# A change to a kernel

A Trainium2 kernel in raw Bass. Each change is traced through the code before it is run; then its result is given, and at the end why.

## The inputs

From the reference program:

~~~python
kernel_name = 'mk_gnn_preln_d1_gnn_r8_d8cb73'
_drawn_inputs = setup_inputs
def setup_inputs(seed: int=0):
    np.random.seed(seed)
    _w = jnp.asarray
    def _rec_inputs():
        import jax
        import jax.numpy as jnp
        _gk = jax.random.key(seed)
        x = -0.0001006 + 1 * jax.random.normal(jax.random.fold_in(_gk, 1), (12500, 48), jnp.float32)
        src = jax.random.randint(jax.random.fold_in(_gk, 2), (400000,), 0, 12500, jnp.int32)
        dst = jnp.minimum((12500 * jax.random.uniform(jax.random.fold_in(_gk, 3), (400000,)) ** 2.0).astype(jnp.int32), 99999)
        _o = jnp.argsort(dst, stable=True)
        src = src[_o]
        dst = dst[_o]
        edge_attr_32 = 0.000189758 + 1.00013 * jax.random.normal(jax.random.fold_in(_gk, 11), (400000, 32), jnp.float32)
        return (x, src, dst, edge_attr_32)
    x, src, dst, edge_attr_32 = _rec_inputs()
    def _L0_gnn_setup():
        import jax, jax.numpy as jnp
        import numpy as np
        N_NODES = 12500
        key = jax.random.key(seed)
        k1, k2, k3, k4, k5, k6 = jax.random.split(key, 6)
        node_dim, edge_dim, hidden = (48, 32, 128)
        E = 200000
        x = jax.random.normal(k1, (N_NODES, node_dim), dtype=jnp.float32)
        edge_index = jax.random.randint(k2, (2, E), 0, N_NODES, dtype=jnp.int64)
        edge_attr = jax.random.normal(k3, (E, edge_dim), dtype=jnp.float32)
        in_dim = 2 * node_dim + edge_dim
        s1 = 1.0 / np.sqrt(in_dim)
        s2 = 1.0 / np.sqrt(hidden)
        W1 = jax.random.uniform(k4, (in_dim, hidden), minval=-s1, maxval=s1, dtype=jnp.float32)
        b1 = jax.random.uniform(k5, (hidden,), minval=-s1, maxval=s1, dtype=jnp.float32)
        W2 = jax.random.uniform(k6, (hidden, node_dim), minval=-s2, maxval=s2, dtype=jnp.float32)
        b2 = jnp.zeros((node_dim,), dtype=jnp.float32)
        return {'x': x, 'edge_index': edge_index, 'edge_attr': edge_attr, 'W1': W1, 'b1': b1, 'W2': W2, 'b2': b2}
    _L0_gnn_all = _L0_gnn_setup()
    _L0_gnn_in = {k: v for k, v in _L0_gnn_all.items() if k in ('W1', 'b1', 'W2', 'b2')}
    del _L0_gnn_all
    return {'x': x, 'src': src, 'dst': dst, 'edge_attr_32': edge_attr_32, 'L0_gnn_W1': _L0_gnn_in['W1'], 'L0_gnn_b1': _L0_gnn_in['b1'], 'L0_gnn_W2': _L0_gnn_in['W2'], 'L0_gnn_b2': _L0_gnn_in['b2']}
def setup_inputs(seed=0):
    import zlib
    import numpy as np
    out = dict(_drawn_inputs(seed))
    spreads = {'L0_gnn_b2': (0.0, 0.1)}
    factors = {}
    for name, (base, spread) in spreads.items():
        noise = np.random.default_rng([zlib.crc32(name.encode()), seed]).standard_normal(out[name].shape)
        drawn = base * np.exp(spread * noise) if base else spread * noise
        out[name] = jnp.asarray(drawn.astype(out[name].dtype))
    for name, factor in factors.items():
        out[name] = (out[name] * factor).astype(out[name].dtype)
    return out
~~~

## The kernel

This version passes the check below. Parts that the changes do not touch are left out, as marked.

~~~python
from contextlib import ExitStack
import concourse.bass as bass
from concourse import mybir
F32 = mybir.dt.float32
I32 = mybir.dt.int32
F32R = mybir.dt.float32r
ALU = mybir.AluOpType
ACT = mybir.ActivationFunctionType
AX = mybir.AxisListType
ds = bass.ds
P = 128
BANK = 512
TILES = 4
SLOTS = 4
WIN = 48
EPS = 1e-5
PAD_NODE = 64
PERIOD = 8
# ... lines 19 to 26 left out
HT_SLOTS = 4
EARLY = 16
# ... lines 29 to 34 stand in the diff
ROUND_TILES = sum(STEP_TILES)
LEAD_TILES = LEAD // ROUND * ROUND_TILES
# ... lines 37 to 39 left out
EXTRA = 2
# ... lines 41 to 44 left out
def gnn(nc, x_rows, x_main, x_last, x_t, src_t, src_p, dst_t, dst_n, edge_t, w1, b1, w2, b2, out_t):
    feat, n_nodes = x_t.shape
    edge_feat, edge_cols = edge_t.shape
    hidden = w1.shape[1]
# ... lines 49 to 54 left out
    items = cycles - 1
    fetched = LEAD + cycles * PERIOD + EXTRA
# ... lines 57 to 68 left out
    e_row = 64
# ... lines 70 to 84 left out
    a_table = nc.dram_tensor("a_table", [padded, hidden], F32).ap()
    b_table = nc.dram_tensor("b_table", [padded, hidden], F32).ap()
# ... lines 87 to 90 left out
    with ctx:
        def sb(name, shape, dt=F32):
            return ctx.enter_context(nc.sbuf_tensor(name, shape, dt))
        def sem(name):
            return ctx.enter_context(nc.semaphore(name))
# ... lines 96 to 99 left out
        gath = sb("gath", [P, SLOTS, TILES, hidden])
        lhs = sb("lhs", [k_rows, SLOTS, e_cols])
# ... lines 102 to 110 stand in the diff
        h_tab = sb("h_tab", [P, BLOCKS * PARTS, words], F32R)
        early_c = sb("early_c", [P, EARLY_C, feat])
# ... lines 113 to 116 left out
        rhs_p = sb("rhs_p", [P, hidden])
# ... lines 118 to 123 left out
        stat = sb("stat", [P, 5, chunk_tiles])
        ident_r = sb("ident_r", [P, P], F32R)
# ... lines 126 to 133 stand in the diff
        iota_part = sb("iota_part", [P, 1])
        base_f = sb("base_f", [1, groups])
# ... lines 136 to 141 left out
        gen_idx = sb("gen_idx", [P, 2], I32)
        gen_dst = sb("gen_dst", [P, 2])
# ... lines 144 to 149 stand in the diff
        win_at = 2 * half_stage
        slot_cols = [STEP_TILES[u % ROUND] * P for u in range(SLOTS)]
        slot_at = [win_at + sum(slot_cols[0:u]) for u in range(SLOTS)]
        dst_bc = [nodes[e_row:e_row + WIN, slot_at[u]:slot_at[u] + slot_cols[u]] for u in range(SLOTS)]
        first_at = win_at + sum(slot_cols)
        first_node = nodes[e_row:e_row + WIN, first_at:first_at + groups]
# ... lines 156 to 159 left out
        gath_cols = gath[:].rearrange("p s t h -> p (s t h)")
        early_b = gath_cols[:, SLOTS * e_cols - EARLY_B * feat:SLOTS * e_cols].rearrange("p (t f) -> p t f", f=feat)
        assert EARLY_B * feat <= e_cols
        pack_low = (key_sb[:, 0:2, :].rearrange("p a c -> p (a c)")[:, 0:chunk_tiles * whole],
                    onehot[:].rearrange("p s t w -> p (s t w)")[:, 0:chunk_tiles * whole])
# ... lines 165 to 198 left out
        gen_z = gath[:, 0, 0, :]
        gen_b = gath[:, 1, 0, :]
        gen_a = gath[:, 2, 0, :]
        gen_zt = gath[:, 3, 0, :]
        ps = ctx.enter_context(nc.psum_tensor("ps", [P, 8, BANK], F32))
# ... lines 204 to 213 stand in the diff
        iota_ps = ps[:, 7, 0:WIN]
        key_iota_ps = ps[:, 7, WIN:WIN + BLOCKS]
# ... lines 216 to 219 left out
        w_in, we_in, w2_in = sem("w_in"), sem("we_in"), sem("w2_in")
        dst_in, dst_nat_in, src_in = sem("dst_in"), sem("dst_nat_in"), sem("src_in")
        dst_float, dst_row_stored = sem("dst_float"), sem("dst_row_stored")
# ... lines 223 to 229 stand in the diff
        stat_step, var_ready, std_ready, rstd_ready = sem("stat_step"), sem("var_ready"), sem("std_ready"), sem("rstd_ready")
# ... lines 231 to 239 left out
        summed, sums_copied, b2_ready = sem("summed"), sem("sums_copied"), sem("b2_ready")
        folded, out_added = sem("folded"), sem("out_added")
# ... lines 242 to 244 left out
        g_prod, g_msg, g_hot, g_sum, g_acc = sem("g_prod"), sem("g_msg"), sem("g_hot"), sem("g_sum"), sem("g_acc")
# ... lines 246 to 260 left out
        waited = sem("waited")
# ... lines 262 to 312 left out
        def p_group(c, it):
            return EARLY + LEAD + PERIOD + (c + it) * (PERIOD + 1)
        def place_p(c, it):
            return 2 * c + 1 + 2 * it if c < EARLY else c + EARLY + it
        def place_e(c, it):
            return 2 * c + 2 * it
        block = ctx.enter_context(nc.Block())
        @block.sync
        def _(sp):
# ... lines 322 to 336 left out
            for s in range(SLOTS):
                sp.dma_start(rhs[e_row:k_rows, s, :], w1[2 * feat:2 * feat + edge_feat, :]).then_inc(we_in, 16)
# ... lines 339 to 346 stand in the diff
                    sp.wait_ge(z_ready, s - SLOTS + 1)
                cols = step_tiles(k) * P
                sp.dma_start(dst_bc[u], dst_flat[:, ds(tile_of(k, it) * P, cols)].partition_broadcast(WIN)
                             ).then_inc(dst_loaded[u], 16)
                sp.dma_start(lhs[e_row:k_rows, u, 0:cols], edge_t[:, ds(tile_of(k, it) * P, cols)]).then_inc(loaded[u], 16)
            def load_key(c, it, first=False):
# ... lines 353 to 355 left out
                sp.dma_start(p_key, key_flat[:, ds(n * e_cols, e_cols)].partition_broadcast(P)).then_inc(p_key_in, 16)
            for c in range(chunks):
# ... lines 358 to 360 left out
                if c == 3:
                    sp.wait_ge(base_stored, 16)
                    sp.dma_start(base_bc, base_row.partition_broadcast(P)).then_inc(base_spread, 16)
# ... lines 364 to 372 left out
                if c == 5:
                    sp.dma_start(out_sb[:, win_at:bc_at], x_t[:, win_at:bc_at]).then_inc(xt_in, 16)
# ... lines 375 to 384 left out
            def load_a(k, it):
                g, u = group_of(k, it), k % SLOTS
                base = sp.value_load(base_i[0:1, ds(g, 1)], min_val=0, max_val=n_nodes - WIN)
                sp.dma_start(rhs[0:WIN, u, :], a_table[ds(base, WIN), :]).then_inc(loaded[u], 16)
            def store_front(k):
                part = slice(k * front_piece, (k + 1) * front_piece)
                if k == 0:
                    sp.wait_ge(settled_ready, 1)
                    sp.wait_ge(out_added, fetched - late)
                    sp.wait_ge(p_out_added, place_p(items - 1, 0))
                front_settled = sp.value_load(settled[0:1, 0:1], min_val=0, max_val=1)
                with sp.If(front_settled > 0):
                    sp.dma_start(out_t[:, part], out_sb[:, part]).then_inc(out_stored, 16)
                with sp.Else():
                    sp.nop()
            def load_tail(g, tile, place, first=False):
                if not first:
                    sp.wait_ge(p_z_ready, place)
                sp.dma_start(p_dst_bc, dst_flat[:, ds(tile * P, e_cols)].partition_broadcast(WIN)).then_inc(p_dst_in, 16)
                sp.dma_start(p_lhs[feat:e_row, :], edge_t[0:edge_feat // 2, ds(tile * P, e_cols)]).then_inc(p_loaded, 16)
# ... lines 405 to 407 left out
                sp.dma_start(rhs_p[e_row:e_row + WIN, :], a_table[ds(base, WIN), :]).then_inc(p_loaded, 16)
# ... lines 409 to 445 left out
            with sp.If(outside > 0):
                sp.wait_ge(out_added, fetched)
                sp.wait_ge(p_out_added, items + EARLY)
                def load_tile(t):
                    sp.dma_start(gen_idx[:, 0:1], src_t[:, ds(t, 1)], allow_slow_non_contiguous=True).then_inc(g_idx_in, 16)
                    sp.dma_start(gen_idx[:, 1:2], dst_t[:, ds(t, 1)], allow_slow_non_contiguous=True).then_inc(g_idx_in, 16)
                    sp.dma_start(lhs[e_row:k_rows, 1, 0:P], edge_t[:, ds(t * P, P)]).then_inc(g_e_in, 16)
                load_tile(0)
                with sp.Fori(1, true_tiles) as t:
                    sp.wait_ge(g_acc, t * rounds)
                    sp.sem_inc(waited)
                    load_tile(t)
                sp.wait_ge(g_acc, true_tiles * rounds)
            with sp.Else():
                sp.wait_ge(out_added, fetched)
                sp.wait_ge(p_out_added, items + EARLY)
            sp.dma_start(out_t[:, front:n_nodes], out_sb[:, front:n_nodes]).then_inc(out_stored, 16)
            front_settled = sp.value_load(settled[0:1, 0:1], min_val=0, max_val=1)
            with sp.If(front_settled < 1):
                for k in range(pieces):
                    part = slice(k * front_piece, (k + 1) * front_piece)
                    sp.dma_start(out_t[:, part], out_sb[:, part]).then_inc(out_stored, 16)
# ... lines 468 to 471 left out
        def _(pool):
# ... lines 473 to 494 left out
            def gather_group(k, it):
                s, u = it * PERIOD + k, k % SLOTS
                pool.wait_ge(idx_ready, s + 1)
                pool.sem_inc(waited)
# ... lines 499 to 517 left out
            with pool.If(outside > 0):
                pool.wait_ge(summed, fetched)
                with pool.Fori(0, true_tiles) as t:
                    pool.wait_ge(g_idx_in, 32 * (t + 1))
                    pool.sem_inc(waited)
# ... lines 523 to 529 left out
        def _(act):
# ... lines 531 to 533 left out
            def keep_hi(c):
# ... lines 535 to 537 left out
                nc.scalar.copy(h_pair[:, c % 2, :, 0:feat], x_sb[:, c * chunk_tiles:(c + 1) * chunk_tiles, :]).then_inc(hi_ready, 1)
# ... lines 539 to 546 left out
            def take_ht(n):
# ... lines 548 to 550 left out
                nc.scalar.copy(h_t[0:2 * feat, n % HT_SLOTS, :], ps_ht[:, n % 2, :]).then_inc(ht_ready, 1)
# ... lines 552 to 559 left out
            act.wait_ge(ident_ready, 1)
            nc.scalar.copy(ident_r[:], ident[:]).then_inc(ident_copied, 1)
            root(0)
            act.wait_ge(w_in, 80)
            nc.scalar.copy(w_ab[:, 0, :, :], w_raw[:]).then_inc(w_hi_ready, 1)
            keep_hi(0)
            take_ht(0)
            for c in range(chunks):
                for u in range(units):
# ... lines 569 to 577 left out
                    if c == chunks - 1 and u == 0:
                        act.wait_ge(src_in, 32)
                        for s in range(SLOTS):
                            nc.scalar.copy(idx[:, s, 0:step_tiles(s)], src_sb[:, ds(tile_of(s, 0), step_tiles(s))]
                                           ).then_inc(idx_ready, 1)
            act.wait_ge(iota_ready, 4)
            nc.scalar.copy(iota_ps, iota_gen[:, 0:WIN]).then_inc(iota_copied, 1)
            nc.scalar.copy(key_iota_ps, key_iota[:]).then_inc(iota_copied, 1)
            act.wait_ge(w2_in, 32)
# ... lines 587 to 591 left out
            act.wait_ge(rel_ready, kinds)
            act.wait_ge(first_ready, 1)
            def take_idx(k, it):
                s, u, n = it * PERIOD + k, k % SLOTS, step_tiles(k)
                act.wait_ge(summed, s - SLOTS + 1)
                nc.scalar.copy(idx[:, u, 0:n], src_sb[:, ds(tile_of(k, it), n)]).then_inc(idx_ready, 1)
# ... lines 598 to 619 stand in the diff
                act.wait_ge(p_run_done, n * runs + r + 1)
                act.wait_ge(p_mask_ready, n + 1)
                if q == 0 and (t >= 2 or c):
                    act.wait_ge(p_h_ready, n * TILES + t - 1)
                act.sem_inc(waited)
                for j in range(RUN_PARTS[q]):
                    at_j = RUN_PARTS[0] * q + j
                    m = nc.scalar.activation(p_sel[:, t % 2, :, at_j], ps_run[:, q, j * words:(j + 1) * words], ACT.Copy,
                                             scale=p_mask[:, at_j, t:t + 1])
                m.then_inc(p_picked, 1)
            def keep_tail_h(place):
                act.wait_ge(p_dst_hot_t, place + 1)
                act.wait_ge(p_turned, place + 1)
                nc.scalar.copy(p_lhs[0:feat, :], ps_p[0:feat, :]).then_inc(p_lhs_ready, 1)
            def keep_early(c, it):
                if c:
                    act.wait_ge(p_turned, place_e(c - 1, it) + 1)
                else:
                    act.wait_ge(early_ready, 3)
                nc.scalar.copy(early_now[:], early_h[:, ds(it * TILES + c * TILES, TILES), :]).then_inc(early_kept, 1)
            def rectify_tail(place, first=False):
                if not first:
                    act.wait_ge(p_folded, place)
                act.sem_inc(waited)
                nc.scalar.activation(p_b2_deg[e_row:e_row + WIN, :], b2_bc[e_row:e_row + WIN, :], ACT.Copy,
                                     scale=p_deg[e_row:e_row + WIN, :]).then_inc(p_b2_ready, 1)
                act.wait_ge(p_z_ready, place + 1)
                nc.scalar.activation(p_r, ps_p.rearrange("p (t h) -> p t h", t=TILES), ACT.Relu).then_inc(p_r_ready, 1)
            def cycle(c, it, first=False, final=False):
                for j in range(PERIOD + EXTRA if final else PERIOD):
# ... lines 650 to 654 left out
                        rectify(k - 3, it)
                    if j == 0 and not first:
# ... lines 657 to 668 stand in the diff
                        rectify_tail(place_e(c - 1, it), c == 1)
                    if j == 4 and not first:
                        keep_tail_h(place_p(c - 1, it))
# ... lines 672 to 679 left out
                    if j == 6 and not first:
                        rectify_tail(place_p(c - 1, it))
# ... lines 682 to 690 left out
            act.dma_start(out_sb[:, bc_at:n_nodes], x_t[:, bc_at:n_nodes]).then_inc(xt_in, 16)
# ... lines 692 to 698 left out
                cycle(EARLY + 2, it)
            cycle(cycles - 1, 0, final=True)
# ... lines 701 to 710 stand in the diff
                with act.Fori(0, true_tiles) as t:
# ... lines 712 to 714 left out
                    nc.scalar.copy(gen_zt, ps[:, 1, 0:P]).then_inc(g_rt, 1)
# ... lines 716 to 718 left out
        def _(dve):
            def stats(c, between=None, aside=None):
                xc = x_sb[:, c * chunk_tiles:(c + 1) * chunk_tiles, :]
                nc.vector.tensor_reduce(stat[:, 0, :], xc, AX.X, ALU.add).then_inc(stat_step, 1)
# ... lines 723 to 725 left out
                nc.vector.scalar_tensor_tensor(
                    xc, stat[:, 0, :].unsqueeze(2).to_broadcast([P, chunk_tiles, feat]), -1.0 / feat, xc,
                    ALU.mult, ALU.add).then_inc(stat_step, 1)
# ... lines 729 to 732 left out
                nc.vector.tensor_reduce(stat[:, 1, :], sq, AX.X, ALU.add).then_inc(stat_step, 1)
# ... lines 734 to 776 left out
            def early_stats(q):
# ... lines 778 to 781 left out
                nc.vector.tensor_reduce(early_stat[:, 0, part], xc, AX.X, ALU.add).then_inc(early_step, 1)
                dve.wait_ge(early_step, 4 * q + 1)
                nc.vector.scalar_tensor_tensor(
                    xc, early_stat[:, 0, part].unsqueeze(2).to_broadcast([P, count, feat]), -1.0 / feat, xc,
                    ALU.mult, ALU.add).then_inc(early_step, 1)
# ... lines 787 to 789 left out
                nc.vector.tensor_reduce(early_stat[:, 1, part], sq, AX.X, ALU.add).then_inc(early_step, 1)
                dve.wait_ge(early_step, 4 * q + 4)
                nc.vector.tensor_scalar(early_stat[:, 2, part], early_stat[:, 1, part], 1.0 / feat, EPS, ALU.mult, ALU.add
# ... lines 793 to 795 left out
            nc.vector.memset(lhs[0:e_row, :, :], 0.0).then_inc(ones_ready, 1)
# ... lines 797 to 801 left out
                                    ).then_inc(w_lo_ready, 1)
# ... lines 803 to 815 stand in the diff
            dve.wait_ge(x_rest, 16)
            dve.wait_ge(x_tail, 16)
            def find_bases():
                dve.wait_ge(dst_in, 16)
                for tiles, bases in zip(by_kind(dst_sb[0:1, :]), bases_by_kind(base_f[:])):
                    nc.vector.tensor_scalar(bases, tiles[..., 0], float(n_nodes - WIN), None, ALU.min).then_inc(base_step, 1)
# ... lines 822 to 826 left out
            def split_keys():
                dve.wait_ge(src_in, 32)
                src_f, part_f, key_f = key_sb[:, 0, :].bitcast(I32), key_sb[:, 1, :], key_sb[:, 2, :]
                nc.vector.tensor_scalar(part_f, src_f, 1.0 / span, 0.25 / span - 0.5, ALU.mult, ALU.add).then_inc(key_step, 1)
                dve.wait_ge(key_step, 1)
                nc.vector.tensor_scalar(part_f, part_f, float(3 << 22), None, ALU.add).then_inc(key_step, 1)
# ... lines 833 to 835 left out
                nc.vector.scalar_tensor_tensor(key_f, part_f, -float(span), src_f, ALU.mult, ALU.add).then_inc(key_step, 1)
            def find_rel():
# ... lines 838 to 842 left out
                for rel, tiles, bases in zip(by_kind(dst_rel[:]), by_kind(dst_sb[:]), bases_by_kind(base_bc)):
                    nc.vector.tensor_tensor(rel, tiles, bases.unsqueeze(len(tiles.shape) - 1).to_broadcast(tiles.shape),
                                            ALU.subtract).then_inc(rel_ready, 1)
# ... lines 846 to 852 left out
            def sum_inside():
                dve.wait_ge(inside_step, 2 * COUNT_PIECES)
                nc.vector.tensor_reduce(covered[:], counted[:], AX.X, ALU.add).then_inc(inside_step, 1)
# ... lines 856 to 880 left out
            def write_early():
# ... lines 882 to 884 left out
                dve.wait_ge(rel_ready, kinds)
# ... lines 886 to 900 left out
            def make_hot(k, it):
                s, u, n = it * PERIOD + k, k % SLOTS, step_tiles(k)
                if k >= SLOTS:
                    dve.wait_ge(summed, s - SLOTS + 1)
# ... lines 905 to 908 left out
            def make_hot_t(k, it):
# ... lines 910 to 912 left out
                if k >= SLOTS:
                    dve.wait_ge(z_ready, s - SLOTS + 1)
                    dve.wait_ge(b2_ready, s - SLOTS + 1)
                cols = step_tiles(k) * P
                nc.vector.tensor_scalar(lhs[0:WIN, u, 0:cols], dst_bc[u], first_node[:, ds(g, 1)], None,
                                        ALU.is_equal, ALU.add, accum_out=deg[:, u:u + 1]).then_inc(hott_ready, 1)
            def add_z(k, it):
# ... lines 920 to 923 left out
                z = gath[:, u, 0:n, :].rearrange("p t h -> p (t h)")
                nc.vector.tensor_tensor(z, ps_z[:, k % 2, 0:n * P], z, ALU.add).then_inc(z_added, 1)
# ... lines 926 to 932 stand in the diff
                    dve.wait_ge(p_out_added, after_p + 1)
# ... lines 934 to 940 stand in the diff
                if t == 0:
# ... lines 942 to 949 left out
            def part_masks(c, it):
# ... lines 951 to 953 left out
                nc.vector.tensor_tensor(
                    p_above, src_sb[:, ds(p_tile(c, it), TILES)].unsqueeze(1).to_broadcast([P, PARTS + 1, TILES]),
# ... lines 956 to 968 left out
            def unpack_words(c, it):
# ... lines 970 to 973 left out
                if c:
                    dve.wait_ge(p_turned, place_p(c - 1, it) + 1)
# ... lines 976 to 991 left out
            def dst_hot_tail(tile, place, first=False):
                if not first:
                    dve.wait_ge(p_summed, place)
# ... lines 995 to 998 left out
            def dst_hot_t_tail(g, place, first=False):
                dve.wait_ge(p_dst_in, 16 * (place + 1))
                dve.wait_ge(p_loaded, 48 * (place + 1))
                if not first:
                    dve.wait_ge(p_z_ready, place)
                    dve.wait_ge(p_b2_ready, place)
# ... lines 1005 to 1007 left out
            def add_out_tail(g, place, it, k):
                base = dve.value_load(base_i[0:1, ds(g, 1)], min_val=0, max_val=n_nodes - WIN)
                dve.wait_ge(p_folded, place + 1)
                dve.wait_ge(out_added, it * PERIOD + k + 1)
                nc.vector.tensor_tensor(out_sb[:, ds(base, WIN)], ps_out_p, out_sb[:, ds(base, WIN)], ALU.add
                                        ).then_inc(p_out_added, 1)
            def cycle(c, it, first=False, final=False, more=True):
                for j in range(PERIOD + EXTRA if final else PERIOD):
# ... lines 1016 to 1025 left out
                    if j == 3 and not first:
                        dst_hot_t_tail(p_group(c - 1, it), place_p(c - 1, it))
# ... lines 1028 to 1031 left out
                    if j == 0 and 0 < c <= EARLY:
                        dst_hot_tail((c - 1 + it) * TILES, place_e(c - 1, it), c == 1)
                    if j == 4 and not first:
                        dst_hot_tail(p_tile(c - 1, it), place_p(c - 1, it))
# ... lines 1036 to 1039 left out
                    if j == 7 and more:
                        key_hot(0, c + 1, it)
# ... lines 1042 to 1048 stand in the diff
                        if ends_e and j == 5:
# ... lines 1050 to 1062 stand in the diff
                        part_masks(c, it)
                    if first and j == 4:
# ... lines 1065 to 1084 left out
            dve.wait_ge(rel_ready, kinds)
# ... lines 1086 to 1102 left out
            cycle(cycles - 2, 0, more=False)
            cycle(cycles - 1, 0, final=True, more=False)
# ... lines 1105 to 1113 stand in the diff
                dve.wait_ge(iota_ready, 6)
                with dve.Fori(0, true_tiles) as t:
                    dve.wait_ge(g_idx_in, 32 * (t + 1))
                    nc.vector.tensor_scalar(gen_dst[:, 0:1], dst_rel[:, ds(t, 1)], 0.0, None, ALU.is_ge).then_inc(g_step, 1)
                    dve.wait_ge(g_step, 6 * t + 1)
                    nc.vector.scalar_tensor_tensor(gen_dst[:, 1:2], dst_rel[:, ds(t, 1)], float(WIN), gen_dst[:, 0:1],
                                                   ALU.is_lt, ALU.mult).then_inc(g_step, 1)
                    dve.wait_ge(g_step, 6 * t + 2)
                    nc.vector.tensor_scalar(gen_dst[:, 0:1], gen_dst[:, 1:2], -1.0, 1.0, ALU.mult, ALU.add
                                            ).then_inc(g_step, 1)
                    dve.wait_ge(g_step, 6 * t + 3)
                    nc.vector.scalar_tensor_tensor(gen_dst[:, 1:2], gen_idx[:, 1:2], 1.0, gen_dst[:, 0:1],
                                                   ALU.add, ALU.mult).then_inc(g_step, 1)
                    dve.wait_ge(g_step, 6 * t + 4)
                    nc.vector.scalar_tensor_tensor(gen_rel[:], gen_dst[:, 1:2].to_broadcast([P, gen_k]), -1.0,
                                                   gen_off[:], ALU.add, ALU.subtract)
                    dve.wait_ge(g_gathered, 32 * (t + 1))
                    dve.wait_ge(g_z, t + 1)
                    nc.vector.tensor_tensor(gen_z, ps[:, 0, 0:hidden], gen_b, ALU.add).then_inc(g_step, 1)
# ... lines 1133 to 1139 stand in the diff
                        k = t * rounds + r
                        nc.vector.tensor_tensor(gen_oh[:], iota_gen[:].unsqueeze(1).to_broadcast([P, gen_k, gen_cols]),
# ... lines 1142 to 1146 left out
                        part = out_sb[:, ds(r * (gen_k * gen_cols), gen_k * gen_cols)].rearrange(
                            "p (k n) -> p k n", k=gen_k)
                        nc.vector.tensor_tensor(part, ps[0:feat, 3:3 + gen_k, 0:gen_cols], part, ALU.add).then_inc(g_acc, 1)
# ... lines 1150 to 1153 left out
        def _(pe):
            def turn_h(n):
# ... lines 1156 to 1159 left out
                for j in range(2):
                    mm = nc.tensor.matmul(ps_ht[:, n % 2, j * P:(j + 1) * P],
                                          h_pair[:, n // units % 2, 2 * (n % units) + j, :], ident_r[:],
                                          start=True, stop=True)
                mm.then_inc(h_turned, 1)
            def products(n):
# ... lines 1166 to 1168 left out
                for j in range(2):
                    for w in range(2):
                        mm = nc.tensor.matmul(ps_ab[:, n % 4, j, :],
                                              h_t[:, n % HT_SLOTS, j * P:(j + 1) * P],
                                              w_ab[:, w, :, :].rearrange("p t h -> p (t h)"), start=(w == 0), stop=(w == 1))
                mm.then_inc(prod_ready, 1)
# ... lines 1175 to 1185 left out
            pe.wait_ge(w2_in, 32)
            pe.wait_ge(ab_ready, chunks * units)
            def make_z(k, it):
# ... lines 1189 to 1192 left out
                for t in range(step_tiles(k)):
                    mm = nc.tensor.matmul(ps_z[:, k % 2, t * P:(t + 1) * P], lhs[:, u, t * P:(t + 1) * P],
                                          rhs[:, u, :], start=True, stop=True)
                mm.then_inc(z_ready, 1)
            def make_sums(k, it):
                s, u = it * PERIOD + k, k % SLOTS
                pe.wait_ge(r_ready, s + 1)
                for t in range(step_tiles(k)):
# ... lines 1201 to 1211 stand in the diff
                    pe.wait_ge(p_picked, n * runs + r - 1)
                for i in range(BLOCKS):
                    first, m = i * PARTS + RUN_PARTS[0] * q, RUN_PARTS[q]
                    mm = nc.tensor.matmul(
# ... lines 1216 to 1218 left out
                mm.then_inc(p_run_done, 1)
            def turn_p(c, it):
                pe.wait_ge(p_unpacked, 2 * (c + it + 1))
                pe.sem_inc(waited)
                for t in range(TILES):
                    mm = nc.tensor.transpose(ps_p[0:feat, t * P:(t + 1) * P], p_h[:, t, :], ident[:])
                mm.then_inc(p_turned, 1)
            def turn_e(c, it):
                pe.wait_ge(early_kept, c + it + 1)
                pe.sem_inc(waited)
                for t in range(TILES):
                    mm = nc.tensor.transpose(ps_p[0:feat, t * P:(t + 1) * P], early_now[:, t, :], ident[:])
                mm.then_inc(p_turned, 1)
            def make_z_tail(place):
                pe.wait_ge(p_lhs_ready, place + 1)
                for t in range(TILES):
                    mm = nc.tensor.matmul(ps_p[:, t * P:(t + 1) * P], p_lhs[:, t * P:(t + 1) * P], rhs_p[:],
                                          start=True, stop=True)
                mm.then_inc(p_z_ready, 1)
            def make_sums_tail(place):
                pe.wait_ge(p_r_ready, place + 1)
                pe.wait_ge(p_dst_hot, place + 1)
                for t in range(TILES):
                    mm = nc.tensor.matmul(ps_sum_p, p_r[:, t, :], p_onehot[:, t, :], start=(t == 0), stop=(t == TILES - 1))
                mm.then_inc(p_summed, 1)
# ... lines 1244 to 1250 stand in the diff
                pe.wait_ge(inside_step, 2 * COUNT_PIECES + 1)
                pe.wait_ge(p_picked, items * runs)
                nc.tensor.matmul(ps_cov, covered[:], ones_col[:], start=True, stop=True).then_inc(cov_summed, 1)
            def cycle(c, it, first=False, final=False):
                ends_e = 0 < c <= EARLY
                for j in range(PERIOD + EXTRA if final else PERIOD):
# ... lines 1257 to 1259 left out
                    if j == 3 and ends_e:
                        make_sums_tail(place_e(c - 1, it))
                    if j == 3 and not first:
                        turn_p(c - 1, it)
                    if j == 1 and ends_e:
                        make_z_tail(place_e(c - 1, it))
                    if j == 5 and not first:
                        make_z_tail(place_p(c - 1, it))
                    if j == 7 and not first:
                        make_sums_tail(place_p(c - 1, it))
                    if j == 7 and c < EARLY:
# ... lines 1271 to 1277 stand in the diff
                    if j == 0 and c > 1:
# ... lines 1279 to 1285 stand in the diff
            make_z(2, 0)
# ... lines 1287 to 1298 left out
            for k in range(fetched, fetched + 3):
# ... lines 1300 to 1307 stand in the diff
            outside = pe.value_load(flag[0:1, 0:1], min_val=0, max_val=n_edges)
            with pe.If(outside > 0):
                pe.wait_ge(out_added, fetched)
                pe.wait_ge(p_out_added, items + EARLY)
                with pe.Fori(0, true_tiles) as t:
                    pe.wait_ge(g_e_in, 16 * (t + 1))
                    pe.sem_inc(waited)
                    nc.tensor.matmul(ps[:, 0, 0:hidden], lhs[e_row:k_rows, 1, 0:P], rhs[e_row:k_rows, 0, :],
                                     start=True, stop=True).then_inc(g_z, 1)
# ... lines 1317 to 1323 stand in the diff
                        pe.wait_ge(g_hot, t * rounds + r + 1)
                        for k in range(gen_k):
                            mm = nc.tensor.matmul(ps[0:feat, 3 + k, 0:gen_cols], gen_msg[:], gen_oh[:, k, :].bitcast(F32),
                                                  start=True, stop=True)
                        mm.then_inc(g_sum, 1)
            with pe.Else():
                pe.nop()
_INS = ["x_rows", "x_main", "x_last", "x_t", "src_t", "src_p", "dst_t", "dst_n", "edge_t", "w1", "b1", "w2", "b2"]
def layouts(x, src, dst, edge, w1, b1, w2, b2):
# ... lines 1333 to 1360 left out
~~~

## The check

Each version is built for the chip and then run in the instruction-level simulator with its race detector on. The run must end, and the outputs must be finite and agree with the reference within bounds. A version can fail by a data race, a semaphore race, a deadlock, NaN or inf, wrong values, a read of memory that it has not written, or a refusal by the build. The simulator fills memory that was never written with NaN and refuses most reads of bytes that still belong to an earlier tile.

## Change 1, to the kernel above

~~~diff
--- before.py
+++ after.py
@@ -29,6 +29,7 @@
 EARLY_A = 32
 EARLY_B = 8
 EARLY_C = 24
+FOLD = 4
 LEAD = 4
 STEP_TILES = (3, 3)
 ROUND = len(STEP_TILES)
@@ -102,9 +103,8 @@
         rhs = sb("rhs", [k_rows, SLOTS, hidden])
         onehot = sb("onehot", [P, SLOTS, TILES, WIN])
         deg = sb("deg", [WIN, SLOTS])
-        b2_deg = sb("b2_deg", [e_row + WIN, 2, feat])
-        pair_ident = sb("pair_ident", [e_row + WIN, 2 * WIN])
-        sums = sb("sums", [P, 2 * WIN])
+        deg_diag = sb("deg_diag", [P, 2, FOLD * WIN])
+        sums = sb("sums", [P, FOLD * WIN])
         sums_p = sb("sums_p", [P, WIN])
         idx = sb("idx", [P, SLOTS, TILES], I32)
         work = sb("work", [P, node_tiles * feat])
@@ -126,8 +126,8 @@
         h_t = sb("h_t", [h_rows, HT_SLOTS, 2 * P], F32R)
         w_raw = sb("w_raw", [h_rows, 2, hidden])
         w_ab = sb("w_ab", [h_rows, 2, 2, hidden], F32R)
-        w2_sb = sb("w2_sb", [hidden, feat])
-        b2_bc = sb("b2_bc", [P, feat])
+        w2_wide = sb("w2_wide", [hidden, P])
+        b2_wide = sb("b2_wide", [P, P])
         ident = sb("ident", [P, P])
         ones_col = sb("ones_col", [P, 1])
         iota_gen = sb("iota_gen", [P, gen_cols])
@@ -144,6 +144,7 @@
         gen_rel = sb("gen_rel", [P, gen_k])
         gen_off = sb("gen_off", [P, gen_k])
         gen_msg = sb("gen_msg", [P, feat])
+        w2_sb, b2_bc = w2_wide[:, 0:feat], b2_wide[:, 0:feat]
         out_sb = nodes[0:feat, 0:n_nodes]
         half_stage = chunk_tiles * 2 * hidden
         ab_stage = nodes[:, 0:2 * half_stage].rearrange("p (b j t h) -> p b j t h", b=2, j=chunk_tiles, t=2)
@@ -204,10 +205,10 @@
         ps_ab = ps[:, 0:4, :].rearrange("p s (j w) -> p s j w", j=2)
         ps_ht = ps[0:2 * feat, 4:6, 0:2 * P]
         ps_z = ps[:, 0:2, :]
-        ps_sum = ps[:, 2, 0:2 * WIN]
-        ps_out = ps[0:feat, 3, 0:2 * WIN]
-        ps_sum_p = ps[:, 2, 2 * WIN:3 * WIN]
-        ps_out_p = ps[0:feat, 3, 2 * WIN:3 * WIN]
+        ps_sum = ps[:, 2, 0:FOLD * WIN]
+        ps_out = ps[:, 3, 0:FOLD * WIN]
+        ps_sum_p = ps[:, 2, FOLD * WIN:(FOLD + 1) * WIN]
+        ps_out_p = ps[0:feat, 3, FOLD * WIN:(FOLD + 1) * WIN]
         ps_cov = ps[0:1, 4, 0:1]
         ps_run = ps[:, 4:6, 0:RUN_PARTS[0] * words]
         ps_p = ps[:, 6, :]
@@ -223,7 +224,7 @@
         tail_zero, ident_zero, ident_ready = sem("tail_zero"), sem("ident_zero"), sem("ident_ready")
         ones_ready, iota_ready, iota_copied = sem("ones_ready"), sem("iota_ready"), sem("iota_copied")
         base_step, base_ready, base_stored, base_spread = sem("base_step"), sem("base_ready"), sem("base_stored"), sem("base_spread")
-        rel_ready, pair_zero, pair_ready = sem("rel_ready"), sem("pair_zero"), sem("pair_ready")
+        rel_ready, wide_ready = sem("rel_ready"), sem("wide_ready")
         first_ready, inside_step = sem("first_ready"), sem("inside_step")
         cov_summed, flag_ready = sem("cov_summed"), sem("flag_ready")
         settled_step, settled_ready = sem("settled_step"), sem("settled_ready")
@@ -339,8 +340,8 @@
             sp.dma_start(rhs_p[0:feat, :], w1[feat:2 * feat, :]).then_inc(we_in, 16)
             sp.dma_start(rhs_p[feat:e_row, :], w1[2 * feat:2 * feat + edge_feat // 2, :]).then_inc(we_in, 16)
             sp.dma_start(rhs_p[e_row + WIN:P, :], w1[2 * feat + edge_feat // 2:2 * feat + edge_feat, :]).then_inc(we_in, 16)
-            sp.dma_start(w2_sb[:], w2).then_inc(w2_in, 16)
-            sp.dma_start(b2_bc[:], b2.partition_broadcast(P)).then_inc(w2_in, 16)
+            sp.dma_start(w2_sb, w2).then_inc(w2_in, 16)
+            sp.dma_start(b2_bc, b2.partition_broadcast(P)).then_inc(w2_in, 16)
             def load_edges(k, it, first):
                 s, u = it * PERIOD + k, k % SLOTS
                 if not first:
@@ -598,22 +599,24 @@
             def weigh_b2(k, it):
                 s, u = it * PERIOD + k, k % SLOTS
                 act.wait_ge(hott_ready, s + 1)
-                if k >= 4:
-                    act.wait_ge(folded, it * (PERIOD // 2) + k // 2 - 1)
+                if k >= 2 * FOLD:
+                    act.wait_ge(folded, it * (PERIOD // FOLD) + k // FOLD - 1)
                 act.sem_inc(waited)
-                r = e_row * (k % 2)
-                nc.scalar.activation(b2_deg[r:r + WIN, k // 2 % 2, :], b2_bc[0:WIN, :], ACT.Copy, scale=deg[:, u:u + 1]
-                                     ).then_inc(b2_ready, 1)
+                c0 = k % FOLD * WIN
+                nc.scalar.activation(deg_diag[0:WIN, k // FOLD % 2, c0:c0 + WIN], ident[0:WIN, 0:WIN], ACT.Copy,
+                                     scale=deg[:, u:u + 1]).then_inc(b2_ready, 1)
             def rectify(k, it):
                 s, u = it * PERIOD + k, k % SLOTS
                 act.wait_ge(z_added, s + 1)
                 z = gath[:, u, 0:step_tiles(k), :]
                 nc.scalar.activation(z, z, ACT.Relu).then_inc(r_ready, 1)
-            def copy_sums(k, it):
+            def copy_sums(k, it, n=FOLD):
                 act.wait_ge(summed, it * PERIOD + k + 1)
-                nc.scalar.copy(sums[:], ps_sum).then_inc(sums_copied, 1)
-            def copy_sums_tail(place):
+                nc.scalar.copy(sums[:, 0:n * WIN], ps_sum[:, 0:n * WIN]).then_inc(sums_copied, 1)
+            def copy_sums_tail(place, k, it):
                 act.wait_ge(p_summed, place + 1)
+                act.wait_ge(summed, it * PERIOD + k + 1)
+                act.sem_inc(waited)
                 nc.scalar.copy(sums_p[:], ps_sum_p).then_inc(p_copied, 1)
             def pick(r, c, it):
                 n, t, q = c + it, r // 2, r % 2
@@ -657,12 +660,12 @@
                         pick(runs - 1, c - 1, it)
                     if j > 0 and not final:
                         pick(j - 1, c, it)
-                    if j % 2 == 0:
+                    if (k - 3) % FOLD == FOLD - 1:
                         copy_sums(k - 3, it)
                     if j == 0 and c > 1:
-                        copy_sums_tail(place_p(c - 2, it))
+                        copy_sums_tail(place_p(c - 2, it), k - 3, it)
                     if j == 4 and 0 < c <= EARLY:
-                        copy_sums_tail(place_e(c - 1, it))
+                        copy_sums_tail(place_e(c - 1, it), k - 3, it)
                     if j == 0 and 0 < c <= EARLY:
                         keep_tail_h(place_e(c - 1, it))
                     if j == 2 and 0 < c <= EARLY:
@@ -701,10 +704,10 @@
             for k in range(fetched, fetched + 3):
                 weigh_b2(k - 3, 0)
                 rectify(k - 3, 0)
-                if k % 2 == 0:
-                    copy_sums(k - 3, 0)
+                if (k - 3) % FOLD == FOLD - 1 or k - 3 == fetched - 1:
+                    copy_sums(k - 3, 0, (k - 3) % FOLD + 1)
                 if k == fetched:
-                    copy_sums_tail(place_p(items - 1, 0))
+                    copy_sums_tail(place_p(items - 1, 0), k - 3, 0)
             act.wait_ge(flag_ready, 1)
             outside = act.value_load(flag[0:1, 0:1], min_val=0, max_val=n_edges)
             with act.If(outside > 0):
@@ -803,13 +806,9 @@
             dve.wait_ge(x_second, 16)
             def set_pair():
                 nc.vector.memset(rhs[0:e_row, :, :], 0.0).then_inc(ones_ready, 1)
-                nc.vector.memset(b2_deg[:], 0.0).then_inc(pair_zero, 1)
-                nc.vector.memset(pair_ident[:], 0.0).then_inc(pair_zero, 1)
-                dve.wait_ge(ident_ready, 1)
-                dve.wait_ge(pair_zero, 2)
-                nc.vector.tensor_copy(pair_ident[0:WIN, 0:WIN], ident[0:WIN, 0:WIN]).then_inc(pair_ready, 1)
-                nc.vector.tensor_copy(pair_ident[e_row:e_row + WIN, WIN:2 * WIN],
-                                      ident[e_row:e_row + WIN, e_row:e_row + WIN]).then_inc(pair_ready, 1)
+                nc.vector.memset(deg_diag[:], 0.0).then_inc(wide_ready, 1)
+                nc.vector.memset(w2_wide[:, feat:P], 0.0).then_inc(wide_ready, 1)
+                nc.vector.memset(b2_wide[:, feat:P], 0.0).then_inc(wide_ready, 1)
                 nc.vector.memset(by_block(node_tiles, BLOCKS * PARTS).bitcast(F32), 0.0).then_inc(wide_zero, 1)
             stats(1, 0, set_pair)
             write_h(1)
@@ -926,7 +925,7 @@
             def add_out(k, it, after_p=None, beside_p=None):
                 bases = [dve.value_load(base_i[0:1, ds(group_of(k - 1 + h, it), 1)], min_val=0, max_val=n_nodes - WIN)
                          for h in range(2)]
-                dve.wait_ge(folded, it * (PERIOD // 2) + k // 2 + 1)
+                dve.wait_ge(folded, it * (PERIOD // FOLD) + k // FOLD + 1)
                 if beside_p is not None:
                     dve.wait_ge(p_folded, beside_p + 1)
                 if after_p is not None:
@@ -934,7 +933,8 @@
                 for h in range(2):
                     if k > 1 or h:
                         dve.wait_ge(out_added, it * PERIOD + k - 1 + h)
-                    nc.vector.tensor_tensor(out_sb[:, ds(bases[h], WIN)], ps_out[:, h * WIN:(h + 1) * WIN],
+                    c0 = (k - 1 + h) % FOLD * WIN
+                    nc.vector.tensor_tensor(out_sb[:, ds(bases[h], WIN)], ps_out[0:feat, c0:c0 + WIN],
                                             out_sb[:, ds(bases[h], WIN)], ALU.add).then_inc(out_added, 1)
             def key_hot(t, c, it):
                 n = c + it
@@ -1042,7 +1042,7 @@
                     make_hot(k, it)
                     make_hot_t(k, it)
                     ends_e = 0 < c <= EARLY
-                    if j % 2:
+                    if j % 2 and k > 6:
                         beside, after = None, None
                         if c > 1:
                             beside, after = {1: (place_p(c - 2, it), None), 3: (None, place_p(c - 2, it))}.get(j, (None, None))
@@ -1050,13 +1050,13 @@
                             beside = place_e(c - 1, it)
                         if ends_e and j == 7:
                             after = place_e(c - 1, it)
-                        if k == 5:
+                        if k == 7:
                             dve.wait_ge(xt_in, 64)
-                        add_out(k - 4, it, after, beside)
+                        add_out(k - 6, it, after, beside)
                     if j == 1 and c > 1:
-                        add_out_tail(p_group(c - 2, it), place_p(c - 2, it), it, k - 4)
+                        add_out_tail(p_group(c - 2, it), place_p(c - 2, it), it, k - 6)
                     if j == 5 and ends_e:
-                        add_out_tail(c - 1 + it, place_e(c - 1, it), it, k - 4)
+                        add_out_tail(c - 1 + it, place_e(c - 1, it), it, k - 6)
                     if j == 7 and c < EARLY:
                         dst_hot_t_tail(c + it, place_e(c, it), first)
                     if j == 0 and not final:
@@ -1105,9 +1105,10 @@
             for k in range(fetched, fetched + 3):
                 add_z(k - 3, 0)
                 if k % 2:
-                    add_out(k - 4, 0, None, place_p(items - 1, 0))
-                    add_out_tail(p_group(items - 1, 0), place_p(items - 1, 0), 0, k - 4)
-            add_out(fetched - 1, 0, place_p(items - 1, 0))
+                    add_out(k - 6, 0, None, place_p(items - 1, 0))
+                    add_out_tail(p_group(items - 1, 0), place_p(items - 1, 0), 0, k - 6)
+            add_out(fetched - 3, 0, place_p(items - 1, 0))
+            add_out(fetched - 1, 0)
             dve.wait_ge(flag_ready, 1)
             outside = dve.value_load(flag[0:1, 0:1], min_val=0, max_val=n_edges)
             with dve.If(outside > 0):
@@ -1133,7 +1134,7 @@
                     dve.wait_ge(g_step, 6 * t + 5)
                     nc.vector.tensor_tensor(gen_z, gen_z, gen_a, ALU.add).then_inc(g_step, 1)
                     dve.wait_ge(g_prod, t + 1)
-                    nc.vector.tensor_tensor(gen_msg[:], ps[:, 2, 0:feat], b2_bc[:], ALU.add).then_inc(g_msg, 1)
+                    nc.vector.tensor_tensor(gen_msg[:], ps[:, 2, 0:feat], b2_bc, ALU.add).then_inc(g_msg, 1)
                     dve.wait_ge(g_step, 6 * t + 6)
                     dve.sem_inc(waited)
                     with dve.Fori(0, rounds) as r:
@@ -1201,11 +1202,11 @@
                     mm = nc.tensor.matmul(ps_sum[:, k % 2 * WIN:(k % 2 + 1) * WIN], gath[:, u, t, :], onehot[:, u, t, :],
                                           start=(t == 0), stop=(t == step_tiles(k) - 1))
                 mm.then_inc(summed, 1)
-            def fold(k, it):
-                pe.wait_ge(sums_copied, it * (PERIOD // 2) + k // 2 + 1)
-                nc.tensor.matmul(ps_out, w2_sb[:], sums[:], start=True, stop=False)
-                nc.tensor.matmul(ps_out, b2_deg[:, k // 2 % 2, :], pair_ident[:], start=False, stop=True
-                                 ).then_inc(folded, 1)
+            def fold(k, it, n=FOLD):
+                pe.wait_ge(sums_copied, it * (PERIOD // FOLD) + k // FOLD + 1)
+                nc.tensor.matmul(ps_out[:, 0:n * WIN], w2_wide[:], sums[:, 0:n * WIN], start=True, stop=False)
+                nc.tensor.matmul(ps_out[:, 0:n * WIN], b2_wide[:], deg_diag[:, k // FOLD % 2, 0:n * WIN],
+                                 start=False, stop=True).then_inc(folded, 1)
             def run_p(r, c, it):
                 n, t, q = c + it, r // 2, r % 2
                 if r >= 2 or c:
@@ -1244,7 +1245,7 @@
             def fold_tail(place):
                 pe.wait_ge(p_copied, place + 1)
                 pe.wait_ge(p_b2_ready, place + 1)
-                nc.tensor.matmul(ps_out_p, w2_sb[:], sums_p[:], start=True, stop=False)
+                nc.tensor.matmul(ps_out_p, w2_sb, sums_p[:], start=True, stop=False)
                 nc.tensor.matmul(ps_out_p, p_b2_deg[e_row:e_row + WIN, :], ident[e_row:e_row + WIN, e_row:e_row + WIN],
                                  start=False, stop=True).then_inc(p_folded, 1)
             def count_all():
@@ -1271,7 +1272,7 @@
                         turn_e(c, it)
                     if not final:
                         run_p(j, c, it)
-                    if j % 2 == 0:
+                    if (k - 3) % FOLD == FOLD - 1:
                         fold(k - 3, it)
                     if final and j == 2:
                         count_all()
@@ -1279,7 +1280,7 @@
                         fold_tail(place_p(c - 2, it))
                     if j == 4 and ends_e:
                         fold_tail(place_e(c - 1, it))
-            pe.wait_ge(pair_ready, 2)
+            pe.wait_ge(wide_ready, 3)
             make_z(0, 0)
             make_z(1, 0)
             make_sums(0, 0)
@@ -1300,8 +1301,8 @@
                 if k == fetched:
                     make_z(k - 1, 0)
                 make_sums(k - 3, 0)
-                if k % 2 == 0:
-                    fold(k - 3, 0)
+                if (k - 3) % FOLD == FOLD - 1 or k - 3 == fetched - 1:
+                    fold(k - 3, 0, (k - 3) % FOLD + 1)
                 if k == fetched:
                     fold_tail(place_p(items - 1, 0))
             pe.wait_ge(flag_ready, 1)
@@ -1317,7 +1318,7 @@
                     pe.wait_ge(g_r, t + 1)
                     nc.tensor.transpose(ps[:, 1, 0:P], gen_z, ident[:]).then_inc(g_turned, 1)
                     pe.wait_ge(g_rt, t + 1)
-                    nc.tensor.matmul(ps[:, 2, 0:feat], gen_zt, w2_sb[:], start=True, stop=True).then_inc(g_prod, 1)
+                    nc.tensor.matmul(ps[:, 2, 0:feat], gen_zt, w2_sb, start=True, stop=True).then_inc(g_prod, 1)
                     pe.wait_ge(g_msg, t + 1)
                     pe.sem_inc(waited)
                     with pe.Fori(0, rounds) as r:
~~~

### Trace

1. Hunks in order.
- Constants: FOLD = 4.
- SBUF: `b2_deg` and `pair_ident` go; `deg_diag` [128,2,192] arrives; `sums` widens from 96 to 192 columns.
- `w2_wide`, `b2_wide` [128,128] replace `w2_sb`, `b2_bc`, which become 48-column views.
- PSUM: `ps_sum` (bank 2) and `ps_out` (bank 3) widen to 192 columns; the tail areas move to 192:240; `ps_out` spans 128 partitions.
- Semaphores: `wide_ready` replaces `pair_zero` and `pair_ready`.
- SP: two DMA destinations are renamed.
- ACT: `weigh_b2` writes a diagonal; `copy_sums` runs per four groups; `copy_sums_tail` gains a `summed` wait.
- DVE: `set_pair` memsets; `add_out` uses quarter columns and lags by k-6; the epilogue gains a second trailing `add_out`.
- PE: `fold` handles four groups with wide operands; the fold conditions, tail operand, start wait and general-path operand change.

2. SBUF growth per partition: `deg_diag` is 2*192*4 = 1536 B and `sums` gains 384 B. The two wide operands gain 2*80*4 = 640 B. Against this, `b2_deg` gives back 384 B and `pair_ident` 384 B. The net growth is 1792 B; the total cannot be formed because many allocations are left out.

3. Are all wide bytes written before PE reads them? `memset(deg_diag[:])`, `memset(w2_wide[:, feat:P])` and `memset(b2_wide[:, feat:P])` each increment `wide_ready`, and PE does `pe.wait_ge(wide_ready, 3)`. Columns 0:48 come from the two DMAs, covered by `pe.wait_ge(w2_in, 32)`. The regions are disjoint. Three increments meet a wait of 3, so this closes.

4. Is the new bias fold correct? `deg_diag[0:WIN, k // FOLD % 2, c0:c0 + WIN]` receives ident scaled per partition by `deg`. Rows 48:128 stay zero. Each row of `b2_wide` is b2, so the product at [f, c] is b2[f]*deg[c]. Reuse of a half: k=8 waits `folded` >= 0+2-1 = 1, which is the fold of groups 0..3. The memset precedes `hott_ready` on DVE, so ACT writes after it. The arithmetic holds.

5. Semaphore counts: `fold(3)` waits `sums_copied` >= 1, `fold(7)` waits 2. `copy_sums` is issued for group k-3 congruent to 3 mod 4. With LEAD 4 and k = 4+8c+j, that is j = 2 and j = 6, the same on ACT and PE. `add_out(1)` and `add_out(3)` wait `folded` >= 1; `add_out(5)` waits 2. These agree, with two folds per PERIOD.

6. Which writer fills the four quarters of `ps_sum`? The reader is `nc.scalar.copy(sums[:, 0:n * WIN], ps_sum[:, 0:n * WIN])`, with n = 4, columns 0:192. The writer in `make_sums` is a context line of the diff, not altered: `nc.tensor.matmul(ps_sum[:, k % 2 * WIN:(k % 2 + 1) * WIN], ...`. By hand:
- group 0 writes columns 0:48;
- group 1 writes 48:96;
- group 2 writes 0:48 with `start=(t == 0)`, replacing group 0;
- group 3 writes 48:96, replacing group 1.
No copy intervenes, since the first `copy_sums(3)` waits `summed` >= 4. Columns 96:192 receive nothing from `make_sums`. The tail writes only 192:240.

7. Are columns 96:192 of bank 2 unwritten, hence NaN? `ps_ab = ps[:, 0:4, :]` split into two halves is written by `products(n)` into `ps_ab[:, n % 4, j, :]`. For n % 4 == 2, j = 0 and 1 cover all 512 columns of bank 2. So the columns hold old table products, finite and written. The matmuls there precede the sums on PE, and `summed` carries the order to ACT. No NaN and no refused read is seen.

8. What follows downstream? `fold(3)` multiplies columns 0:192 of `sums` by W2. `add_out(1)` takes c0 = 0 and 48 for groups 0 and 1, but those columns carry the sums of groups 2 and 3. `add_out(3)` takes c0 = 96 and 144 for groups 2 and 3 and gets W2 applied to stale table values. A middle fold, groups 8c..8c+3, repeats this. The final partial fold has `fetched - 1` congruent to 1 mod 4, n = 2, and is right because only columns 0:96 are read. Every full fold is wrong, far beyond rounding.

9. Does the overwriting race with ACT? `make_sums(4)` on PE follows `fold(3)`, which waits for `copy_sums(3)`. The Trainium skill's PSUM page says matmuls start and complete in program order, so writing twice on PE is ordered, merely wrong.

10. Bank 2 beside the tail: `copy_sums_tail` now waits `summed` for group k-3, and PE's `fold_tail` waits `p_copied` at the same j, before later sums. At j = 4 and j = 0 that closes the concurrent access.

11. Bank 3 in the steady state: `add_out` of 8c+2 and 8c+3 is at j = 5, and the next fold at j = 6 depends through `summed`, `r_ready` and `z_added` on a later DVE instruction of group 8c+7. DVE is strict FIFO, so the reads come before it. The tail fold at j = 4 gains the same chain from step 10's new wait, and `beside` holds the j = 5 read until `p_folded`.

12. Bank 3 in the epilogue: at k = fetched+2, DVE does `add_z(fetched - 1)` and only then `add_out(fetched - 3, ...)`, reading columns 96:192. PE's `fold(fetched - 1, 0, 2)` writes columns 0:96 of the same bank once `sums_copied` arrives, which depends on `add_z` but not on that `add_out`. The PSUM page forbids a TensorE write and a VectorE read in one bank and quadrant at once. No printed wait orders them. The bytes are disjoint, and in time PE must first pass through the ReLU, the sums and the copy, while DVE needs two register loads and two short adds. A collision is possible, not certain.

13. Operands: `w2_sb` and `b2_bc` are now access patterns and are passed without `[:]`; slicing such as `b2_bc[e_row:e_row + WIN, :]` remains legal. Bank 3's 192 columns fit the 512 limit. `out_added` in `add_out_tail(..., k - 6)` waits k-5, which the preceding `add_out(k - 6)` reaches. No deadlock is visible.

14. Weighing: the two-column indexing left in `make_sums` against a four-column consumer is certain on every schedule and gives finite, wrong sums. The unordered bank 3 pair of step 12 is a possible race, dependent on timing at the very end. The forecast is a completed run whose output disagrees with the reference.

Verdict before the run: it gives wrong values (chance of passing: 2 in 100).

### Result

The version failed with a data race.

~~~text
PsumBankConflict: PSUM bank conflict (core 0): PE WRITE(ps) and the earlier DVE READ(ps) both use PSUM bank 3, partitions 0-31, and nothing orders them: the earlier instruction is DVE instruction #5700 and engine PE is only synchronized with DVE instructions through #5698.
Prior Instruction I-7353 : DVE TensorTensor out=[dt.float32@nodes_set:R[DVE_tmp_7356][[12544, 48], [1, 48]]] in=[dt.float32@ps_set+1680:[[4096, 48], [1, 48]], dt.float32@nodes_set:R[DVE_tmp_7356][[12544, 48], [1, 48]]] op=AluOpType.add  update:S[out_added]++1
Current Instruction I-9327 :  PE Matmult wait:S[sums_copied]>=220 out=[dt.float32@ps_set+1536:[[4096, 128], [1, 96]]] in=[dt.float32@sums_set:[[192, 128], [1, 96]], dt.float32@w2_wide_set:[[128, 128], [1, 128]]] start_tensor_calc=True stop_tensor_calc=False tile_size=(128, 128) tile_position=(0, 0) 
~~~

## Trying a fix

Step 12 found this race: offset 1680 is bank 3, column 144, `add_out(fetched - 3, ...)`; PE's 96-column write at 1536 is `fold(fetched - 1, 0, 2)`. PE must wait for that `out_added` count. Step 6's two-quarter `make_sums` indexing also needs `FOLD`.

~~~diff
--- before.py
+++ after.py
@@ -1200,5 +1200,5 @@
                 pe.wait_ge(r_ready, s + 1)
                 for t in range(step_tiles(k)):
-                    mm = nc.tensor.matmul(ps_sum[:, k % 2 * WIN:(k % 2 + 1) * WIN], gath[:, u, t, :], onehot[:, u, t, :],
+                    mm = nc.tensor.matmul(ps_sum[:, k % FOLD * WIN:(k % FOLD + 1) * WIN], gath[:, u, t, :], onehot[:, u, t, :],
                                           start=(t == 0), stop=(t == step_tiles(k) - 1))
                 mm.then_inc(summed, 1)
@@ -1303,4 +1303,6 @@
                 make_sums(k - 3, 0)
                 if (k - 3) % FOLD == FOLD - 1 or k - 3 == fetched - 1:
+                    if k - 3 == fetched - 1:
+                        pe.wait_ge(out_added, fetched - 2)
                     fold(k - 3, 0, (k - 3) % FOLD + 1)
                 if k == fetched:
~~~

`add_out(fetched - 3, ...)` raises `out_added` to `fetched - 2`, so both bank 3 reads finish before the last fold. That call needs only folds PE has already issued, and the last two increments follow the new wait through `folded`, so neither deadlock nor semaphore race is expected. `make_sums` now fills the four quarters that `add_out` reads. The remaining risk is a fault in left-out lines that the race hid, chiefly wrong values; it looks small. Chance of passing: 88 in 100.

The patched version passed the check.

The passing run confirms that the added wait and the `k % FOLD` columns work together; neither hunk was tested alone, and the patched version was not run on a chip. The wait cures the race by giving the pair a real order. Issuing `add_out(fetched - 3, ...)` before `add_z(fetched - 1, 0)` on DVE would supply that order too.

## Why change 1 failed

The deciding rule comes from the Trainium skill's PSUM page: two engines that share a bank and quadrant need an order, even on disjoint columns. Before the change, `add_out(k - 4, ...)` at k = 879 preceded `add_z(877)`, whose completion leads to the last fold; the lag `k - 6` removed that protection. A chip raises PSUM_COLLISION only if the accesses overlap in time; the short DVE adds may finish first, so harm from this pair is unclear.

The trace in hindsight. Step 12 found the exact pair, but called it "A collision is possible, not certain", and step 14 ranked it below the wrong values as "dependent on timing at the very end". That assumed that the check needs an actual overlap. The check runs with its race detector on, and step 12 itself had established "No printed wait orders them"; a missing order is enough, and it is reported during the run, before outputs are compared with the reference. Those two facts, both available beforehand, gave the data race.

Steps 6 and 8 hold: `ps_sum[:, k % 2 * WIN:(k % 2 + 1) * WIN]` does feed wrong quarters. The patched version changes it to `k % FOLD`, so it does not have that second fault. The failing run stopped at the race, so the wrong values were not reached, and no run shows them alone.

To carry over. When a change delays the reads of a PSUM bank, recheck, in the epilogue as well as in the loop, that each read is still ordered before the next TensorE write there, either by a wait on the read's own completion or by its place before the compute instruction or drain on its own engine whose completion releases that write. With an order-based detector, rank an unordered bank pair above wrong values, which only the final comparison would show.
